# A change to a kernel

A Trainium2 kernel in raw Bass. Each change is traced through the code before it is run; then its result is given, and at the end why.

## The inputs

From the reference program:

~~~python
kernel_name = 'mk_decoder_preln_d2_seqx_r8_1dfb91'
~~~

The reference program's inputs, by name, type and shape:

~~~text
x: float32 [8, 128, 128]
ctx_1024: float32 [8, 128, 128]
mask_Bx1xSxS2_ik1: int32 [8, 1, 128, 128]
L0_attn_W_in: float32 [128, 128]
L0_attn_W_val: float32 [128, 128]
L0_attn_W_q: float32 [128, 128]
L0_attn_W_mix: float32 [4, 128]
L0_attn_W_rout: float32 [128, 128]
L0_attn_W_up: float32 [128, 128]
L0_attn_W_gate: float32 [128, 128]
L0_attn_W_down: float32 [128, 128]
L0_attn_logit_decay: float32 [4, 32]
L0_attn_initial_state: float32 [4, 32]
L0_xattn_Wq: float32 [128, 128]
L0_xattn_bq: float32 [128]
L0_xattn_Wk: float32 [128, 128]
L0_xattn_bk: float32 [128]
L0_xattn_Wv: float32 [128, 128]
L0_xattn_bv: float32 [128]
L0_xattn_Wo: float32 [128, 128]
L0_xattn_bo: float32 [128]
L0_ffn_router_w: float32 [16, 128]
L0_ffn_bias: float32 [16]
L0_ffn_gate_w: float32 [16, 128, 128]
L0_ffn_up_w: float32 [16, 128, 128]
L0_ffn_down_w: float32 [16, 128, 128]
L0_ffn_sh_gate_w: float32 [128, 256]
L0_ffn_sh_up_w: float32 [128, 256]
L0_ffn_sh_down_w: float32 [256, 128]
L1_attn_lt_w_in: float32 [384, 128]
L1_attn_lt_b_in: float32 [384]
L1_attn_lt_w_out: float32 [128, 128]
L1_attn_lt_b_out: float32 [128]
L1_attn_st_w_in: float32 [384, 128]
L1_attn_st_b_in: float32 [384]
L1_attn_st_w_out: float32 [128, 128]
L1_attn_st_b_out: float32 [128]
L1_attn_protos: float32 [8, 128]
L1_attn_fus_w: float32 [128, 256]
L1_attn_fus_b: float32 [128]
L1_ffn_centroids: float32 [8, 128]
L1_ffn_W1: float32 [8, 128, 512]
L1_ffn_b1: float32 [8, 512]
L1_ffn_W2: float32 [8, 512, 128]
L1_ffn_b2: float32 [8, 128]
~~~

## The kernel

This version passes the check below. Parts that the changes do not touch are left out, as marked.

~~~python
from contextlib import ExitStack
import concourse.bass as bass
from concourse import mybir
F32 = mybir.dt.float32
F16 = mybir.dt.float16
BF16 = mybir.dt.bfloat16
I32 = mybir.dt.int32
ALU = mybir.AluOpType
ACT = mybir.ActivationFunctionType
X = mybir.AxisListType.X
B, S, D = 8, 128, 128
H, HD = 16, 8
# ... lines 13 to 18 stand in the diff
RSQRT_BITS = float(0x5F3759DF)
LN_STEPS = 13
NS = 4
# ... lines 22 to 24 left out
SEGS = 8
# ... lines 26 to 29 left out
        self.kind, self.i, self.n, self.norm = kind, i, n, norm
def one(ap):
    return ap.rearrange("p a n -> p (a n)")
def program(nc, A, out):
    ctx = ExitStack()
    with ctx:
        def sb(name, shape, dt=F32):
            return ctx.enter_context(nc.sbuf_tensor(name, shape, dt))
        def pb(name, cols):
            return ctx.enter_context(nc.psum_tensor(name, [128, cols], F32))
        def sem(name):
            return ctx.enter_context(nc.semaphore(name))
# ... lines 42 to 50 left out
        halley = sb("halley", [128, HALF])
        rstd = sb("rstd", [128, HALF])
        ident = sb("ident", [128, 128])
# ... lines 54 to 69 stand in the diff
        b2_sb = sb("b2_sb", [E1, D])
        wg = sb("wg", [128, B * S])
        cand = sb("cand", [128, B * S])
        local_gate = sb("local_gate", [128, B * S])
        states = sb("states", [128, B * S])
# ... lines 75 to 78 left out
        ctxT = sb("ctxT", [128, 2, S])
        ctx_tok = sb("ctx_tok", [128, 2, D])
        mask_in = sb("mask_in", [128, 2, S], I32)
        qkv = sb("qkv", [128, 2, 3 * D])
        rope_c = sb("rope_c", [128, 2, 2 * D])
# ... lines 84 to 89 stand in the diff
        smax = sb("smax", [128, 2, H])
        probs = sb("probs", [128, 2, 2, 1024])
        p_hi = sb("p_hi", [128, 2, 2, 1024], F16)
        p_lo = sb("p_lo", [128, 2, 2, 1024], F16)
        rsum = sb("rsum", [128, 2, H])
        av_h = sb("av_h", [128, 2, H, HD])
# ... lines 96 to 98 left out
        longT = sb("longT", [128, 2, S])
        short = sb("short", [128, 2, D])
        shortT = sb("shortT", [128, 2, S])
        lone = sb("lone", [128, 2, 2])
        lone_x = sb("lone_x", [128, 2, D])
        seg_m = sb("seg_m", [128, 2, 4])
# ... lines 105 to 112 stand in the diff
        rstd_any = sb("rstd_any", [128, 2])
        sg = sb("sg", [128, B, E0])
# ... lines 115 to 137 left out
        sc = [pb("sc0", 1024), pb("sc1", 1024)]
        bk4, bk5, bk6, bk7 = (pb(f"bk{n}", 512) for n in (4, 5, 6, 7))
        bk7h = bk7[:, :].bitcast(F16)
# ... lines 141 to 143 left out
        ld_x, ld_wa, ld_wb, ld_const, ld_ctx_t, ld_ctx, ld_mask = (
            sem(n) for n in ("ld_x", "ld_wa", "ld_wb", "ld_const", "ld_ctx_t", "ld_ctx", "ld_mask"))
        wait_held = sem("wait_held")
        ld_w0 = [sem("ld_w0a"), sem("ld_w0b")]
        ld_w1 = [sem("ld_w1a"), sem("ld_w1b")]
        stored = sem("stored")
        ready, made = sem("ready"), sem("made")
        ln_step, xn_done, xnT_ps, xnT_sb, x_done, x_end = (
            sem(n) for n in ("ln_step", "xn_done", "xnT_ps", "xnT_sb", "x_done", "x_end"))
        a_mix_ps, a_mix, a_mixT, a_sub, a_exp, a_proj, a_sig, a_silu, a_upd, a_scan, a_upg, a_qs, a_rs, a_read, a_out = (
            sem("a_" + n) for n in ("mix_ps", "mix", "mixT", "sub", "exp", "proj", "sig", "silu", "upd", "scan",
                                    "upg", "qs", "rs", "read", "out"))
        qk_ps, v_ps, rope_m, rope_rd, qkv_sb, v_sb = (
            sem(n) for n in ("qk_ps", "v_ps", "rope_m", "rope_rd", "qkv_sb", "v_sb"))
        u_hi, u_lo, u_stack_ps, u_qkT, u_s, u_max, u_mhi, u_m, u_qm_ps, u_qmT = (
            sem("u_" + n) for n in ("hi", "lo", "stack_ps", "qkT", "s", "max", "mhi", "m", "qm_ps", "qmT"))
        u_st, u_exp, u_phi_a, u_phi_d, u_plo_d, u_plo_p, u_vhi, u_vlo, u_av, u_rsum, u_norm, u_ao = (
# ... lines 161 to 168 stand in the diff
        c_gu, c_silu, c_act, c_y, c_acc = (sem("c_" + n) for n in ("gu", "silu", "act", "y", "acc"))
        f_h, f_gelu, f_y, f_acc = (sem("f_" + n) for n in ("h", "gelu", "y", "acc"))
# ... lines 171 to 182 left out
        def segment(j):
            first = isinstance(j, int) and j == 0
            return Pair("segment", j, UNITS_D + 2 if first else UNITS_D + 6 * j, None)
# ... lines 186 to 191 stand in the diff
            return qkv[:, s, 0:D], qkv[:, s, D:2 * D], qkv[:, s, 2 * D:]
        def attention_b(engine, stage):
# ... lines 194 to 216 left out
        B_LT, B_ST, B_STO, B_FUS = 768, 1152, 1536, 1664
# ... lines 218 to 221 left out
        def _(sp):
            sp.dma_start(x_all[:, :, :], A["x"].rearrange("b s d -> s b d")).then_inc(ld_x, 16)
# ... lines 224 to 230 stand in the diff
            sp.dma_start(wd[:, :], A["wd"]).then_inc(ld_wb, 16)
            sp.dma_start(lt_bo[:, :], A["lt_bo"]).then_inc(ld_wb, 16)
            sp.dma_start(r_w[:, :], A["r_w"]).then_inc(ld_wb, 16)
            sp.dma_start(r_bias[:, :], A["r_bias"].partition_broadcast(128)).then_inc(ld_wb, 16)
            sp.dma_start(b2_sb[:, :], A["b2"]).then_inc(ld_wb, 16)
            def load_ctx_t(i):
                sp.dma_start(ctxT[:, :, :], A["ctx_t"][bass.ds(i, 1)].rearrange("a d b s -> (a d) b s")
                             if not isinstance(i, int) else A["ctx_t"][i]).then_inc(ld_ctx_t, 16)
            load_ctx_t(0)
            with sp.Fori(1, B // 2) as i:
                sp.wait_ge(v_ps, 2 * i)
                load_ctx_t(i)
            for e in range(2):
                sp.dma_start(w0[:, e, :], A["w0"][e]).then_inc(ld_w0[e], 16)
            with sp.Fori(1, E0ALL // 2) as p:
                for slot in range(2):
                    sp.wait_ge(c_y, 4 * p - 2 + 2 * slot)
                    sp.dma_start(w0[:, slot, :], A["w0"][bass.ds(2 * p + slot, 1)].rearrange("a d n -> (a d) n"))\
                      .then_inc(ld_w0[slot], 16)
            def load_pair(i):
                pick = (lambda a: a[i]) if isinstance(i, int) else (
                    lambda a: a[bass.ds(i, 1)].rearrange("a d b s -> (a d) b s"))
                sp.dma_start(ctx_tok[:, :, :], pick(A["ctx"])).then_inc(ld_ctx, 16)
                sp.dma_start(mask_in[:, :, :], pick(A["mask"])).then_inc(ld_mask, 16)
            load_pair(0)
            for e in range(2):
                sp.dma_start(w1[:, e, :], A["w1"][e]).then_inc(ld_w1[e], 16)
            with sp.Fori(1, B // 2) as i:
                sp.wait_ge(u_vlo, UNITS_D + 4 + 6 * i)
                load_pair(i)
            with sp.Fori(1, E1 // 2) as p:
                for slot in range(2):
                    sp.wait_ge(f_y, 4 * p - 2 + 2 * slot)
                    sp.dma_start(w1[:, slot, :], A["w1"][bass.ds(2 * p + slot, 1)].rearrange("a d n -> (a d) n"))\
                      .then_inc(ld_w1[slot], 16)
            sp.wait_ge(f_acc, 2 * E1)
            sp.dma_start(out.rearrange("b s d -> s b d"), x_all[:, :, :]).then_inc(stored, 16)
            sp.wait_ge(stored, 16)
        @block.gpsimd
        def _(pool):
# ... lines 271 to 284 stand in the diff
            heads = lambda a: a.rearrange("p (h c) -> p h c", c=HD)
            def stage(r, p, q, late=None):
                if q:
                    for s in range(2):
                        pool.wait_ge(u_phi_d, q.n + s + 1)
                        pool.tensor_tensor(p_lo[:, s, 1, :], probs[:, s, 1, :], p_hi[:, s, 1, :], ALU.subtract)\
                            .then_inc(u_plo_p, 1)
                if p:
                    for s in range(2):
                        _, _, v = parts(p, s)
                        pool.wait_ge(u_vhi, p.n + s + 1)
# ... lines 296 to 305 stand in the diff
            attention_b(pool, stage)
            attention_de(pool, stage)
        @block.scalar
        def _(act):
            def evac_xT(dst, src, count):
                act.wait_ge(xnT_ps, count)
                act.activation(dst, src, ACT.Copy).then_inc(xnT_sb, 1)
# ... lines 313 to 321 left out
            for k, (dst, banks) in enumerate(((cand, (bank_c, bank_d)), (local_gate, (bk4[:, :], bk5[:, :])))):
                for h in range(2):
                    act.wait_ge(a_proj, 3 + 2 * k + h)
                    act.activation(dst[:, h * 512:(h + 1) * 512], banks[h], ACT.Silu).then_inc(a_silu, 1)
# ... lines 326 to 329 left out
            def exps(n, s):
                for half in range(2):
                    act.wait_ge(u_st, 2 * n + half + 1)
                    act.activation(probs[:, s, half, :], sc[half][:, :], ACT.Exp, scale=HD ** -0.5).then_inc(u_exp, 1)
            def probs_high(n, s):
                act.wait_ge(u_exp, 2 * n + 1)
                act.activation(p_hi[:, s, 0, :], probs[:, s, 0, :], ACT.Copy).then_inc(u_phi_a, 1)
            def inputs(r):
                for s in range(2):
                    if r.kind != "given" and not (isinstance(r.n, int) and r.n == 0):
                        act.wait_ge(u_vlo, r.n)
                    if r.kind == "cross":
                        act.wait_ge(v_ps, r.n + s + 1)
                        act.activation(qkv[:, s, 2 * D:], bk6[:, 384:512], ACT.Copy).then_inc(v_sb, 1)
# ... lines 344 to 353 stand in the diff
            def stacks_m(n, s):
                act.wait_ge(u_qm_ps, n + 1)
                act.activation(qmT[:, s, :, :].rearrange("p a b -> p (a b)"), bk7h[:, 0:512], ACT.Copy)\
                   .then_inc(u_qmT, 1)
# ... lines 358 to 368 left out
            def stage(r, p, q, late=None):
                if q:
                    exps(q.n, 0)
                if late:
                    act.wait_ge(d_long_ps, late.i + 1)
                    act.activation(longT[:, :, :].rearrange("p s t -> p (s t)"), bk5[:, 0:256], ACT.Identity,
                                   bias=lt_bo[:, 0:1]).then_inc(d_long, 1)
# ... lines 376 to 380 left out
                if late:
                    act.wait_ge(d_shT_ps, late.i + 1)
                    act.activation(shortT[:, :, :].rearrange("p s t -> p (s t)"), bk5[:, 256:512], ACT.Copy)\
                       .then_inc(d_shT, 1)
# ... lines 385 to 393 left out
                    inputs(r)
                if p:
# ... lines 396 to 403 stand in the diff
            act.wait_ge(r_low, 1)
            act.activation(sg[:, :, :], sg[:, :, :], ACT.Exp, scale=-1.0)\
# ... lines 406 to 422 left out
            for h in range(2):
                act.wait_ge(gT_ps, h + 1)
                act.activation(gatesT[:, h * 512:(h + 1) * 512], (bk6, bk7)[h][0:E1, :], ACT.Copy).then_inc(gT_sb, 1)
            def gelu(n, k):
                slot = k // 2
                for fc in range(FC1):
                    act.wait_ge(f_h, 4 * n + fc + 1)
                    act.activation(hid[:, k % 2, fc, :], (bank_a, bank_b, bank_c, bank_d)[fc], ACT.Gelu,
                                   bias=w1[:, slot, 1024 + fc:1025 + fc]).then_inc(f_gelu, 1)
# ... lines 432 to 435 left out
        def _(pe):
            def transposes(dst, first, count, group):
                for k in range(count):
                    pe.wait_ge(xn_done, first + k + 1)
# ... lines 440 to 448 stand in the diff
            pe.wait_ge(ld_wa, 32)
            W = {name: wa[:, k * D:(k + 1) * D] for k, name in
                 enumerate(("in", "val", "gate", "q", "up", "rout", "down"))}
# ... lines 452 to 477 left out
            for h in range(2):
# ... lines 479 to 481 left out
                for b in range(HALF):
                    t = slice(h * 512 + b * 128, h * 512 + b * 128 + 128)
                    dst = (bk4, bk5)[h][:, b * 128:(b + 1) * 128]
# ... lines 485 to 487 left out
            def stack_T(p, q, s):
                n = p.n + s
                pe.wait_ge(u_lo, n + 1)
                if s == 1:
                    pe.wait_ge(u_qkT, n)
# ... lines 493 to 557 stand in the diff
                    pe.wait_ge(u_norm, n)
                for half in range(2):
                    if half == 0:
                        pe.wait_ge(u_plo_d, n + 1)
                    else:
                        pe.wait_ge(u_plo_p, n + 1)
                    for jj in range(2):
                        for g in range(G):
                            c = slice((jj * G + g) * 128, (jj * G + g + 1) * 128)
                            h = 4 * g + 2 * half + jj
                            pe.matmul(AV[:, h, :], p_hi[:, s, half, c], v_split[:, s, h, :], start=True, stop=False)
                            mm = pe.matmul(AV[:, h, :], p_lo[:, s, half, c], v_split[:, s, h, :],
                                           start=False, stop=True)
                mm.then_inc(u_av, 1)
# ... lines 572 to 578 left out
            def inputs(r, q):
                if q and r.kind != "given":
                    pe.wait_ge(u_norm, q.n + 2)
                if r.kind == "cross":
                    pe.wait_ge(ld_ctx_t, 16 * r.i + 16)
                    pe.wait_ge(xnT_sb, XT_B + r.i + 1)
                    for s in range(2):
# ... lines 586 to 597 left out
                        pe.matmul(bk6[:, 384:512], ctxT[:, s, :], wb[:, 4 * D:5 * D], start=False, stop=True,
                                  skip_group_check=True).then_inc(v_ps, 1)
                elif r.kind in ("long", "segment"):
                    at, bias, count = (0, B_LT, 4 * r.i) if r.kind == "long" else (3, B_ST, 4 * r.i + 2)
                    pe.wait_ge(xnT_sb, XT_D + r.i + 1)
                    for s in range(2):
                        if s == 1:
                            pe.wait_ge(qkv_sb, count + s)
                        add_bias(bk5[:, 0:384], bias, 384)
                        pe.matmul(bk5[:, 0:384], xnT[:, s * S:(s + 1) * S], wd[:, at * D:(at + 3) * D],
                                  start=False, stop=True, skip_group_check=True).then_inc(qk_ps, 1)
                        if r.kind == "segment":
                            mm = pe.matmul(bk6[:, 384 + 8 * s:392 + 8 * s], xnT[:, s * S:(s + 1) * S], wd[:, 10 * D:],
# ... lines 611 to 628 stand in the diff
                if late:
                    pe.wait_ge(x_done, OUT_D + late.i + 1)
                for s in range(2):
                    pe.wait_ge(u_ao, q.n + s + 1)
                    mm = pe.transpose(bk4[:, 256 + 128 * s:384 + 128 * s], ao[:, s, :], ident[:, :])
                mm.then_inc(aoT_ps, 1)
                if q.kind == "cross":
# ... lines 636 to 638 left out
                    for s in range(2):
                        add_bias(bk5[:, 128 * s:128 * s + 128], B_O, 128)
# ... lines 641 to 648 stand in the diff
                    dst = bk4[:, 128 * s:128 * s + 128]
                    add_bias(dst, B_STO, 128)
                    mm = pe.matmul(dst, aoT[:, 1, s, :], wd[:, 7 * D:8 * D], start=False, stop=True,
                                   skip_group_check=True)
                mm.then_inc(d_short_ps, 1)
            def late_transposes(late):
                pe.wait_ge(d_short, late.i + 1)
                pe.wait_ge(d_long, late.i + 1)
                for s in range(2):
                    mm = pe.transpose(bk5[:, 256 + 128 * s:384 + 128 * s], short[:, s, :], ident[:, :])
                mm.then_inc(d_shT_ps, 1)
            def late_fusion(late):
                pe.wait_ge(d_shT, late.i + 1)
                for s in range(2):
                    dst = bk4[:, 128 * s:128 * s + 128]
                    add_bias(dst, B_FUS, 128)
                    pe.matmul(dst, longT[:, s, :], wd[:, 8 * D:9 * D], start=False, stop=False,
                              skip_group_check=True)
                    mm = pe.matmul(dst, shortT[:, s, :], wd[:, 9 * D:10 * D], start=False, stop=True,
                                   skip_group_check=True)
                mm.then_inc(o_ps, 1)
            def stage(r, p, q, late=None):
# ... lines 671 to 677 stand in the diff
                    scores_T(q, 1)
                if late:
                    late_transposes(late)
                if p:
                    if p.kind == "given":
                        pe.wait_ge(e_mask, p.i + 1)
                    stack_T(p, q, 1)
# ... lines 685 to 696 stand in the diff
                    values(q.n + 1, 1)
# ... lines 698 to 710 stand in the diff
            transposes(bk5[:, :], XN_C + 4, 4, None)
            for b in range(B):
                if b % HALF == 0:
                    pe.wait_ge(xnT_sb, XT_C + b // HALF + 1)
                mm = pe.matmul(bk6[:, E0 * b:E0 * (b + 1)], xnT_all[:, b * S:(b + 1) * S], r_w[:, 0:E0],
# ... lines 716 to 804 left out
        def _(dve):
            def norm(first, count, group, at=0, any_valid=None):
# ... lines 807 to 835 left out
                if any_valid is not None:
                    dve.tensor_tensor(rstd_any[:, :], rstd[:, 0:2], mask_any[:, :, 1], ALU.mult).then_inc(e_q, 1)
                    dve.wait_ge(e_q, any_valid + 1)
                    scale = rstd_any
                for k in range(count):
                    dve.tensor_scalar(xn[:, at + k, :], seq(first + k), mv[:, k, 0:1], scale[:, k:k + 1],
                                      ALU.subtract, ALU.mult).then_inc(xn_done, 1)
# ... lines 843 to 845 left out
            norm(4, 4, 1)
            dve.wait_ge(ld_const, 48)
# ... lines 848 to 853 stand in the diff
            def step(op):
                steps[0] += 1
# ... lines 856 to 863 stand in the diff
            step(dve.tensor_reduce(mix_m[:, :], mix_e[:, :, :], X, ALU.add))
            step(dve.reciprocal(mix_m[:, :], mix_m[:, :]))
            step(dve.tensor_tensor(mix_e[:, :, :], mix_e[:, :, :], mix_m[:, :].unsqueeze(2).to_broadcast([128, B, NS]),
# ... lines 867 to 895 left out
            for h in range(2):
                xs = x_all[:, HALF * h:HALF * (h + 1), :].rearrange("p b d -> p (b d)")
                dve.wait_ge(a_out, h + 1)
                dve.tensor_tensor(xs, (bk4, bk5)[h][:, :], xs, ALU.add).then_inc(x_done, 1)
            dve.wait_ge(x_done, 2)
# ... lines 901 to 922 stand in the diff
                dve.tensor_copy(p_hi[:, s, 1, :], probs[:, s, 1, :]).then_inc(u_phi_d, 1)
                dve.wait_ge(u_phi_a, n + 1)
                dve.tensor_tensor(p_lo[:, s, 0, :], probs[:, s, 0, :], p_hi[:, s, 0, :], ALU.subtract)\
                   .then_inc(u_plo_d, 1)
            def normalise(n, s):
                r = rsum[:, s, :]
                dve.wait_ge(u_av, n + 1)
                dve.reciprocal(r, AV[:, :, 2 * HD]).then_inc(u_rsum, 1)
                dve.wait_ge(u_rsum, n + 1)
                wide = r.unsqueeze(2).to_broadcast([128, H, HD])
                dve.tensor_tensor(av_h[:, s, :, :], AV[:, :, 0:HD], wide, ALU.mult)
                dve.tensor_tensor(av_l[:, s, :, :], AV[:, :, HD:2 * HD], wide, ALU.mult).then_inc(u_norm, 1)
                dve.wait_ge(u_norm, n + 1)
                dve.tensor_tensor(heads_of(ao[:, s, :]), av_h[:, s, :, :], av_l[:, s, :, :], ALU.add).then_inc(u_ao, 1)
            def rotate(p):
                for s in range(2):
# ... lines 939 to 943 left out
                    dve.tensor_tensor(qkv[:, s, 0:2 * D], rope_c[:, s, :], rope_s[:, s, :], ALU.add).then_inc(rope_m, 1)
            def inputs_segment(p):
                i = p.i
                logits = bk6[:, 384:400].rearrange("p (s e) -> p s e", s=2)
                each = lambda a: a.unsqueeze(2).to_broadcast([128, 2, SEGS])
                falling = small[:, 0:SEGS].unsqueeze(1).to_broadcast([128, 2, SEGS])
                dve.wait_ge(d_seg_ps, i + 1)
                dve.tensor_reduce(seg_m[:, :, 0], logits, X, ALU.max).then_inc(d_lx, 1)
                dve.wait_ge(d_lx, 9 * i + 1)
                dve.tensor_tensor(seg_c[:, :, :], logits, each(seg_m[:, :, 0]), ALU.is_equal).then_inc(d_lx, 1)
                dve.wait_ge(d_lx, 9 * i + 2)
                dve.tensor_tensor(seg_c[:, :, :], seg_c[:, :, :], falling, ALU.mult).then_inc(d_lx, 1)
# ... lines 956 to 965 stand in the diff
                dve.wait_ge(d_cnt_ps, i + 1)
                dve.tensor_tensor(seg_cnt[:, :, :], in_each, onehot[:, :, :], ALU.mult).then_inc(d_lx, 1)
                dve.wait_ge(d_lx, 9 * i + 6)
                dve.tensor_reduce(seg_m[:, :, 2], seg_cnt[:, :, :], X, ALU.add).then_inc(d_lx, 1)
            def alone(p):
                i = p.i
                dve.wait_ge(d_lx, 9 * i + 7)
                dve.tensor_scalar(lone[:, :, 0], seg_m[:, :, 2], 1.0, None, ALU.is_equal)
                dve.tensor_scalar(lone[:, :, 1], seg_m[:, :, 2], 1.0, None, ALU.not_equal).then_inc(d_lx, 1)
                dve.wait_ge(d_lx, 9 * i + 8)
                for s in range(2):
                    op = dve.tensor_scalar(lone_x[:, s, :], xn[:, s, :], lone[:, s, 0:1], None, ALU.mult)
                op.then_inc(d_lx, 1)
            def inputs_given(p):
                i = p.i
                dve.wait_ge(ld_mask, 16 * i + 16)
                dve.tensor_scalar(masked[:, :, :], mask_in[:, :, :], 0, None, ALU.is_equal).then_inc(e_any, 1)
                dve.wait_ge(e_any, 3 * i + 1)
                dve.tensor_reduce(mask_any[:, :, 0], masked[:, :, :], X, ALU.min).then_inc(e_any, 1)
                dve.wait_ge(e_any, 3 * i + 2)
                dve.tensor_scalar(mask_any[:, :, 1], mask_any[:, :, 0], 0.0, None, ALU.is_equal).then_inc(e_any, 1)
                dve.wait_ge(e_any, 3 * i + 3)
# ... lines 988 to 990 left out
                op.then_inc(e_mask, 1)
            def outputs(q):
                if q.kind == "cross":
                    dve.wait_ge(o_ps, q.i + 1)
                    dve.tensor_tensor(both(q.i), of_pair(bk5), both(q.i), ALU.add).then_inc(x_done, 1)
                elif q.kind == "given":
                    for s in range(2):
                        dve.wait_ge(u_ao, q.n + s + 1)
                        dve.tensor_tensor(seq(2 * q.i + s), ao[:, s, :], seq(2 * q.i + s), ALU.add).then_inc(x_end, 1)
# ... lines 1000 to 1003 left out
            def stage(r, p, q, late=None):
# ... lines 1005 to 1010 left out
                if late:
                    dve.wait_ge(d_short_ps, late.i + 1)
                    for s in range(2):
                        op = dve.scalar_tensor_tensor(short[:, s, :], bk4[:, 128 * s:128 * s + 128], lone[:, s, 1:2],
                                                      lone_x[:, s, :], ALU.mult, ALU.add)
                    op.then_inc(d_short, 1)
                if p and p.kind == "segment":
                    if late:
                        dve.wait_ge(d_short, late.i + 1)
                    alone(p)
# ... lines 1021 to 1037 stand in the diff
                        if p.kind == "cross":
                            dve.wait_ge(v_sb, p.n + s + 1)
                        dve.tensor_copy(v_split[:, s, :, 0:HD], heads_of(v)).then_inc(u_vhi, 1)
                if r and r.kind == "cross":
                    rotate(r)
                if r and r.kind == "segment":
# ... lines 1044 to 1051 left out
                if r:
                    for s in range(2):
                        if r.kind == "cross":
                            dve.wait_ge(rope_m, r.n + s + 1)
                        elif r.kind == "given":
                            dve.wait_ge(xn_done, XN_D + 2 * r.norm + s + 1)
                        else:
                            dve.wait_ge(qkv_sb, 4 * r.i + (2 if r.kind == "segment" else 0) + s + 1)
# ... lines 1060 to 1067 stand in the diff
            norm(0, 4, LN_C)
            dve.wait_ge(xnT_ps, XT_C + 1)
            norm(4, 4, LN_C + 1)
# ... lines 1071 to 1077 left out
            def top(k, values, rest, width):
# ... lines 1079 to 1176 left out
            wide = wsum[:, :].unsqueeze(2).to_broadcast([128, B, E1])
            dve.tensor_tensor(gates1[:, :, :], s1, wide, ALU.mult).then_inc(r_step, 2)
# ... lines 1179 to 1189 left out
def kernel(**inputs):
# ... lines 1191 to 1196 left out
    L1, R1 = "L1_attn_", "L1_ffn_"
    feature = np.arange(D)
    partner = feature // HD * HD + (feature + HD // 2) % HD
    inv = 1.0 / 10000.0 ** (np.arange(0, HD, 2, dtype=np.float32) / np.float32(HD))
# ... lines 1201 to 1206 stand in the diff
    down = np.concatenate([a[R0 + "down_w"], a[R0 + "sh_down_w"].reshape(2, 128, D)])
    fus = T(L1 + "fus_w")
    arrays = {
        "x": a["x"],
        "ctx": pairs(a["ctx_1024"]),
# ... lines 1212 to 1218 stand in the diff
        "decay": np.stack([a[L0 + "logit_decay"].ravel(), a[L0 + "initial_state"].ravel()], axis=1),
        "wb": np.concatenate([T(X0 + "Wq"), T(X0 + "Wq")[:, partner], T(X0 + "Wk"), T(X0 + "Wk")[:, partner],
                              T(X0 + "Wv"), T(X0 + "Wo")], axis=1),
        "rope": np.concatenate([cos, cos, sin, sin], axis=1),
        "wd": np.concatenate([T(L1 + "lt_w_in"), T(L1 + "st_w_in"), T(L1 + "lt_w_out"), T(L1 + "st_w_out"),
# ... lines 1224 to 1230 stand in the diff
        "b2": a[R1 + "b2"],
        "w0": np.concatenate([gate, up, down], axis=2),
        "w1": np.concatenate([a[R1 + "W1"], a[R1 + "W2"].reshape(E1, FC1, 128, D).transpose(0, 2, 1, 3)
                              .reshape(E1, 128, FC1 * D), a[R1 + "b1"].reshape(E1, FC1, 128).transpose(0, 2, 1)], axis=2),
# ... lines 1235 to 1244 left out
~~~

## The check

Each version is built for the chip and then run in the instruction-level simulator with its race detector on. The run must end, and the outputs must be finite and agree with the reference within bounds. A version can fail by a data race, a semaphore race, a deadlock, NaN or inf, wrong values, a read of memory that it has not written, or a refusal by the build. The simulator fills memory that was never written with NaN and refuses most reads of bytes that still belong to an earlier tile. The race detector takes semaphore waits and drains, with what follows from them, as order. Queue order serves between TensorE's matmuls and transposes, except in the row-tile case below; on another engine it does not order a compute instruction's write after an earlier compute instruction's read, whatever the distance. It also counts as data races, when nothing orders them, two engines on one PSUM bank and 32-partition quadrant, reads included; two matmuls from different row tiles of one tiling mode into one bank and quadrant; and two Pool instructions in which different Q7 cores both read or both write the same 16 partitions, the cores being counted from each operand's start partition. A wait on an engine's compute instruction covers its earlier compute instructions. Most reads of SBUF or PSUM bytes last written under another tensor's name are refused, padding included.

## Change 1, to the kernel above

~~~diff
--- before.py
+++ after.py
@@ -13,6 +13,7 @@
 G, J = 4, 4
 SLOT = 32
 SPLIT_ROWS = 24
+BITS = 6
 MAX_SCALE = 256.0
 BIG = float(2 ** 100)
 EPS = 1e-5
@@ -54,16 +55,17 @@
         ident_h = sb("ident_h", [128, 128], F16)
         ident_b = sb("ident_b", [128, 128], BF16)
         ones_f = sb("ones_f", [128, 128])
-        ones_h = sb("ones_h", [1, 128], F16)
+        ones_h = sb("ones_h", [2, 128], F16)
         rope = sb("rope", [128, 512])
-        small = sb("small", [128, 24])
+        small = sb("small", [128, 24 + 2 * BITS * SEGS])
         wa = sb("wa", [128, 7 * D + NS])
         decay_in = sb("decay_in", [128, 2])
         wb = sb("wb", [128, 6 * D])
         wd = sb("wd", [128, 10 * D + SEGS])
-        bias_in = sb("bias_in", [1, 2176])
-        bias_hi = sb("bias_hi", [1, 2176], F16)
-        bias_lo = sb("bias_lo", [1, 2176], F16)
+        bias_in = sb("bias_in", [2, 2176])
+        bias_hi = sb("bias_hi", [2, 2176], F16)
+        bias_lo = sb("bias_lo", [2, 2176], F16)
+        bias = sb("bias", [2, 2176], F16)
         lt_bo = sb("lt_bo", [128, 1])
         r_w = sb("r_w", [128, E0 + E1])
         r_bias = sb("r_bias", [128, E0])
@@ -84,6 +86,8 @@
         rope_s = sb("rope_s", [128, 2, 2 * D])
         q_stack = sb("q_stack", [128, 2, H * SLOT], F16)
         k_stack = sb("k_stack", [128, 2, H * SLOT], F16)
+        q_seg = sb("q_seg", [128, 2, H * SLOT], F16)
+        k_seg = sb("k_seg", [128, 2, H * SLOT], F16)
         v_split = sb("v_split", [128, 2, H, 2 * HD + 1], F16)
         qkT = sb("qkT", [128, 2, 8, S], F16)
         qmT = sb("qmT", [128, 2, G, S], F16)
@@ -105,8 +109,8 @@
         seg_c = sb("seg_c", [128, 2, SEGS])
         onehot = sb("onehot", [128, 2, SEGS])
         seg_cnt = sb("seg_cnt", [128, 2, SEGS])
-        seg_ab = sb("seg_ab", [128, 2, 2, 128], BF16)
-        segT = sb("segT", [128, 2, 2, S], BF16)
+        seg_code = sb("seg_code", [128, 2, 2 * BITS, SEGS])
+        seg_bits = sb("seg_bits", [128, 2, 2 * BITS])
         masked = sb("masked", [128, 2, S])
         mask_any = sb("mask_any", [128, 2, 2])
         mask_b = sb("mask_b", [128, 2, S], BF16)
@@ -161,8 +165,8 @@
             sem("u_" + n) for n in ("st", "exp", "phi_a", "phi_d", "plo_d", "plo_p", "vhi", "vlo", "av", "rsum",
                                     "norm", "ao"))
         aoT_ps, aoT_sb, o_ps = (sem(n) for n in ("aoT_ps", "aoT_sb", "o_ps"))
-        d_seg_ps, d_seg, d_cnt_ps, d_ab, d_segT_ps, d_segT, d_long_ps, d_long, d_short_ps, d_lx, d_short, d_shT_ps, d_shT, e_mask, e_q, e_any = (
-            sem(n) for n in ("d_seg_ps", "d_seg", "d_cnt_ps", "d_ab", "d_segT_ps", "d_segT", "d_long_ps", "d_long",
+        d_seg_ps, d_onehot, d_bits_m, d_bits, d_cnt_ps, d_long_ps, d_long, d_short_ps, d_lx, d_short, d_shT_ps, d_shT, e_mask, e_q, e_any = (
+            sem(n) for n in ("d_seg_ps", "d_onehot", "d_bits_m", "d_bits", "d_cnt_ps", "d_long_ps", "d_long",
                              "d_short_ps", "d_lx", "d_short", "d_shT_ps", "d_shT", "e_mask", "e_q", "e_any"))
         r_ps, r_low, r_exp, r_step, gT_ps, gT_sb, b2_ps, b2_add = (
             sem(n) for n in ("r_ps", "r_low", "r_exp", "r_step", "gT_ps", "gT_sb", "b2_ps", "b2_add"))
@@ -186,6 +190,8 @@
         def given(j):
             last = isinstance(j, int) and j == B // 2 - 1
             return Pair("given", j, UNITS_D + 22 if last else UNITS_D + 8 + 6 * j, 7 if last else 2 * j + 2)
+        def stacks_of(p):
+            return (q_seg, k_seg, SPLIT_ROWS + BITS) if p.kind == "segment" else (q_stack, k_stack, SPLIT_ROWS)
         def parts(p, s):
             if p.kind == "given":
                 return xn[:, 2 + s, :], ctx_tok[:, s, :], ctx_tok[:, s, :]
@@ -224,7 +230,7 @@
             sp.dma_start(ident[:, :], A["ident"]).then_inc(ld_const, 16)
             sp.dma_start(wa[:, :], A["wa"]).then_inc(ld_wa, 16)
             sp.dma_start(decay_in[:, :], A["decay"]).then_inc(ld_wa, 16)
-            sp.dma_start(bias_in[:, :], A["bias"]).then_inc(ld_const, 16)
+            sp.dma_start(bias_in[:, :], A["bias"].partition_broadcast(2)).then_inc(ld_const, 16)
             sp.dma_start(small[:, :], A["small"]).then_inc(ld_const, 16)
             sp.dma_start(wb[:, :], A["wb"]).then_inc(ld_wb, 16)
             sp.dma_start(rope[:, :], A["rope"]).then_inc(ld_wb, 16)
@@ -271,14 +277,13 @@
             pool.memset(ones_f[:, :], 1.0).then_inc(ready, 1)
             pool.memset(ones_h[:, :], 1.0)
             pool.memset(q_stack[:, :, :], 0.0)
+            pool.memset(q_seg[:, :, :], 0.0)
             pool.memset(k_stack[:, :, :], 0.0).then_inc(ready, 1)
             pool.memset(v_split[:, :, :, 2 * HD:], 1.0)
             pool.memset(ranked[:, :, E0:], SENTINEL)
             pool.memset(ranked1[:, :, E1:], SENTINEL)
             pool.memset(comb[:, E0:, :], 1.0)
-            pool.memset(seg_ab[:, :, :, SEGS + 1:], 0.0)
-            pool.memset(seg_ab[:, :, 0, SEGS:SEGS + 1], 1.0)
-            pool.memset(seg_ab[:, :, 1, SEGS:SEGS + 1], -BIG)
+            pool.memset(k_seg[:, :, :].rearrange("p s (h c) -> p s h c", c=SLOT)[:, :, :, 30:32], MAX_SCALE)
             pool.wait_ge(ready, 2)
             pool.memset(k_stack[:, :, :].rearrange("p s (h c) -> p s h c", c=SLOT)[:, :, :, 24:26], MAX_SCALE)\
                 .then_inc(ready, 1)
@@ -296,10 +301,11 @@
                         pool.tensor_tensor(v_split[:, s, :, HD:2 * HD], heads(v), v_split[:, s, :, 0:HD],
                                            ALU.subtract).then_inc(u_vlo, 1)
                 if r:
+                    q_all, k_all, _ = stacks_of(r)
                     for s in range(2):
                         qq, kk, _ = parts(r, s)
-                        qs = q_stack[:, s, :].rearrange("p (h c) -> p h c", c=SLOT)
-                        ks = k_stack[:, s, :].rearrange("p (h c) -> p h c", c=SLOT)
+                        qs = q_all[:, s, :].rearrange("p (h c) -> p h c", c=SLOT)
+                        ks = k_all[:, s, :].rearrange("p (h c) -> p h c", c=SLOT)
                         pool.wait_ge(u_hi, r.n + s + 1)
                         pool.tensor_tensor(qs[:, :, 16:24], heads(qq), qs[:, :, 0:8], ALU.subtract)
                         pool.tensor_tensor(ks[:, :, 8:16], heads(kk), ks[:, :, 0:8], ALU.subtract).then_inc(u_lo, 1)
@@ -344,10 +350,6 @@
                     elif r.kind != "given":
                         act.wait_ge(qk_ps, 8 + 4 * r.i + (2 if r.kind == "segment" else 0) + s + 1)
                         act.activation(qkv[:, s, :], bk5[:, 0:384], ACT.Copy).then_inc(qkv_sb, 1)
-            def segments(r):
-                act.wait_ge(d_segT_ps, r.i + 1)
-                act.activation(segT[:, :, :, :].rearrange("p s a t -> p (s a t)"),
-                               bk7h[:, 0:512].bitcast(BF16), ACT.Copy).then_inc(d_segT, 1)
             def stacks(n, s):
                 act.wait_ge(u_stack_ps, n + 1)
                 act.activation(qkT[:, s, :, :].rearrange("p a b -> p (a b)"), bk7h, ACT.Copy).then_inc(u_qkT, 1)
@@ -396,8 +398,6 @@
                     stacks_m(p.n + 1, 1)
                 if q:
                     outputs(q)
-                if r and r.kind == "segment":
-                    segments(r)
             attention_b(act, stage)
             evac_xT(xnT_all[:, 0:512], bk4[:, :], XT_C + 1)
             evac_xT(xnT_all[:, 512:1024], bk5[:, :], XT_C + 2)
@@ -440,9 +440,7 @@
                     mm = pe.transpose(dst[:, k * 128:(k + 1) * 128], xn[:, k, :], ident[:, :])
                 mm.then_inc(xnT_ps, 1)
             def add_bias(dst, at, width):
-                pe.matmul(dst, ones_h[:, :], bias_hi[:, at:at + width], start=True, stop=True)
-                return pe.matmul(dst, ones_h[:, :], bias_lo[:, at:at + width], start=False, stop=True,
-                                 skip_group_check=True)
+                pe.matmul(dst, ones_h[:, :], bias[:, at:at + width], start=True, stop=True)
             pe.wait_ge(ld_const, 48)
             transposes(bk4[:, :], 0, 4, 0)
             transposes(bk5[:, :], 4, 4, 1)
@@ -493,65 +491,61 @@
                 elif q:
                     pe.wait_ge(u_qmT, q.n + 2)
                 if s == 0 and p.kind == "segment":
-                    pe.wait_ge(d_segT, p.i + 1)
+                    pe.wait_ge(d_bits, p.i + 1)
+                q_all, k_all, _ = stacks_of(p)
                 for g in range(G):
-                    pe.transpose(bk7h[:, g * 128:(g + 1) * 128], q_stack[:, s, g * 128:(g + 1) * 128], ident_h[:, :])
+                    pe.transpose(bk7h[:, g * 128:(g + 1) * 128], q_all[:, s, g * 128:(g + 1) * 128], ident_h[:, :])
                 for g in range(G):
-                    mm = pe.transpose(bk7h[:, 512 + g * 128:640 + g * 128], k_stack[:, s, g * 128:(g + 1) * 128],
+                    mm = pe.transpose(bk7h[:, 512 + g * 128:640 + g * 128], k_all[:, s, g * 128:(g + 1) * 128],
                                       ident_h[:, :])
                 mm.then_inc(u_stack_ps, 1)
-            def mask_pass(dst, s, mask, swap):
+            def mask_pass(dst, s, swap):
                 wide = dst.rearrange("p (g q) -> p g q", g=G)
-                if mask == "segment":
-                    pe.matmul(wide, segT[:, s, 0, :], segT[:, s, 1:2, :].to_broadcast([128, G, S]),
+                if swap:
+                    pe.matmul(wide, mask_b[:, s, :], ident_b[:, :].unsqueeze(1).to_broadcast([128, G, S]),
                               start=True, stop=True)
                 else:
-                    eye = ident_b[:, :].unsqueeze(1).to_broadcast([128, G, S])
-                    bias = mask_b[:, s, :]
-                    if swap:
-                        pe.matmul(wide, bias, eye, start=True, stop=True)
-                    else:
-                        pe.matmul(wide, ident_b[:, :], mask_b[:, s:s + 1, :].to_broadcast([128, G, S]),
-                                  start=True, stop=True)
+                    pe.matmul(wide, ident_b[:, :], mask_b[:, s:s + 1, :].to_broadcast([128, G, S]),
+                              start=True, stop=True)
             def heads(s, half, rows, stationary, moving, mask, swap):
                 if mask:
                     for jj in range(2):
-                        mask_pass(sc[half][:, jj * 512:(jj + 1) * 512], s, mask, swap)
+                        mask_pass(sc[half][:, jj * 512:(jj + 1) * 512], s, swap)
                 for g in range(G):
                     for jj in range(2):
                         r = slice(32 * (2 * half + jj), 32 * (2 * half + jj) + rows)
                         mm = pe.matmul(sc[half][:, jj * 512 + g * 128:jj * 512 + (g + 1) * 128],
                                        stationary(r, g), moving(r, g), start=not mask, stop=True,
-                                       skip_group_check=bool(mask))
+                                       skip_group_check=mask)
                 return mm
             def scores(p, q, s):
                 n = p.n + s
-                mask = p.kind if p.kind in ("segment", "given") else None
+                rows = SPLIT_ROWS + BITS if p.kind == "segment" else SPLIT_ROWS
                 pe.wait_ge(u_qkT, n + 1)
                 for half in range(2):
                     if s == 1:
                         pe.wait_ge(u_max, 2 * n - 1 + half)
                     elif q:
                         pe.wait_ge(u_exp, 2 * q.n + 3 + half)
-                    heads(s, half, SPLIT_ROWS, lambda r, g: qkT[r, s, g, :], lambda r, g: qkT[r, s, 4 + g, :],
-                          mask, False).then_inc(u_s, 1)
-            def stack_maxima(n, s):
+                    heads(s, half, rows, lambda r, g: qkT[r, s, g, :], lambda r, g: qkT[r, s, 4 + g, :],
+                          p.kind == "given", False).then_inc(u_s, 1)
+            def stack_maxima(p, s):
+                n, q_all = p.n + s, stacks_of(p)[0]
                 pe.wait_ge(u_m, n + 1)
                 if s == 1:
                     pe.wait_ge(u_qmT, n)
                 for g in range(G):
-                    mm = pe.transpose(bk7h[:, g * 128:(g + 1) * 128], q_stack[:, s, g * 128:(g + 1) * 128],
+                    mm = pe.transpose(bk7h[:, g * 128:(g + 1) * 128], q_all[:, s, g * 128:(g + 1) * 128],
                                       ident_h[:, :])
                 mm.then_inc(u_qm_ps, 1)
             def scores_T(q, s):
                 n = q.n + s
-                mask = q.kind if q.kind in ("segment", "given") else None
                 pe.wait_ge(u_qmT, n + 1)
                 for half in range(2):
                     if s == 1:
                         pe.wait_ge(u_exp, 2 * n - 1 + half)
                     heads(s, half, SLOT, lambda r, g: qkT[r, s, 4 + g, :], lambda r, g: qmT[r, s, g, :],
-                          mask, True).then_inc(u_st, 1)
+                          q.kind == "given", True).then_inc(u_st, 1)
             def values(n, s):
                 pe.wait_ge(u_vlo, n + 1)
                 if s == 1:
@@ -611,18 +605,12 @@
                                            start=True, stop=True)
                     if r.kind == "segment":
                         mm.then_inc(d_seg_ps, 1)
-            def segments(r, p):
-                pe.wait_ge(d_ab, r.i + 1)
+            def segments(r):
+                pe.wait_ge(d_onehot, r.i + 1)
                 for s in range(2):
                     mm = pe.matmul(bk6[:, 400 + 8 * s:408 + 8 * s], ones_f[:, :], onehot[:, s, :],
                                    start=True, stop=True)
                 mm.then_inc(d_cnt_ps, 1)
-                pe.wait_ge(u_qmT, p.n + 2)
-                for s in range(2):
-                    for k in range(2):
-                        mm = pe.transpose(bk7h[:, 256 * s + 128 * k:256 * s + 128 * k + 128].bitcast(BF16),
-                                          seg_ab[:, s, k, :], ident_b[:, :])
-                mm.then_inc(d_segT_ps, 1)
             def outputs(r, q, late):
                 if q.kind == "given":
                     return
@@ -641,8 +629,10 @@
                         mm = pe.matmul(bk5[:, 128 * s:128 * s + 128], aoT[:, 0, s, :], wb[:, 5 * D:], start=False,
                                        stop=True, skip_group_check=True)
                     mm.then_inc(o_ps, 1)
-            def late_projections(late):
+            def late_projections(late, p):
                 pe.wait_ge(aoT_sb, AO_D + 2 * late.i + 2)
+                if p:
+                    pe.wait_ge(qkv_sb, 4 * p.i + 4)
                 pe.matmul(bk5[:, 0:256], wd[:, 6 * D:7 * D], aoT[:, 0, :, :].rearrange("p s t -> p (s t)"),
                           start=True, stop=True).then_inc(d_long_ps, 1)
                 for s in range(2):
@@ -671,7 +661,7 @@
                 if q:
                     scores_T(q, 0)
                 if late:
-                    late_projections(late)
+                    late_projections(late, p)
                 if p:
                     stack_T(p, q, 0)
                 if q:
@@ -685,12 +675,11 @@
                     scores(p, q, 0)
                 if late:
                     late_fusion(late)
+                if q:
+                    values(q.n, 0)
                 if p:
                     scores(p, q, 1)
-                if q:
-                    values(q.n, 0)
-                if p:
-                    stack_maxima(p.n, 0)
+                    stack_maxima(p, 0)
                 if r:
                     normed(r)
                 if q:
@@ -698,13 +687,13 @@
                 if r:
                     inputs(r, q)
                 if p:
-                    stack_maxima(p.n + 1, 1)
+                    stack_maxima(p, 1)
                 if q:
                     outputs(r, q, late)
                 if r and r.kind == "segment":
-                    segments(r, p)
+                    segments(r)
             pe.wait_ge(ready, 3)
-            pe.wait_ge(made, 2)
+            pe.wait_ge(made, 4)
             pe.wait_ge(ld_wb, 7 * 16)
             attention_b(pe, stage)
             transposes(bk4[:, :], XN_C, 4, None)
@@ -848,6 +837,8 @@
             dve.tensor_copy(ident_h[:, :], ident[:, :])
             dve.tensor_copy(ident_b[:, :], ident[:, :])
             dve.tensor_copy(bias_hi[:, :], bias_in[:, :]).then_inc(made, 1)
+            dve.wait_ge(made, 1)
+            dve.tensor_tensor(bias_lo[:, :], bias_in[:, :], bias_hi[:, :], ALU.subtract).then_inc(made, 1)
             mix = bk6[:, 0:B * NS].rearrange("p (b n) -> p b n", b=B)
             dve.wait_ge(a_mix_ps, 1)
             steps = [0]
@@ -856,8 +847,11 @@
                 op.then_inc(a_scan, 1)
                 dve.wait_ge(a_scan, steps[0])
             step(dve.tensor_reduce(mix_m[:, :], mix, X, ALU.max))
-            dve.wait_ge(made, 1)
-            dve.tensor_tensor(bias_lo[:, :], bias_in[:, :], bias_hi[:, :], ALU.subtract).then_inc(made, 1)
+            dve.wait_ge(made, 2)
+            dve.tensor_scalar(bias_lo[:, :], bias_lo[:, :], ident[0:2, 1:2], None, ALU.mult).then_inc(made, 1)
+            dve.wait_ge(made, 3)
+            dve.scalar_tensor_tensor(bias[:, :], bias_hi[:, :], ident[0:2, 0:1], bias_lo[:, :], ALU.mult, ALU.add)\
+               .then_inc(made, 1)
             dve.tensor_tensor(mix_e[:, :, :], mix, mix_m[:, :].unsqueeze(2).to_broadcast([128, B, NS]), ALU.subtract)\
                .then_inc(a_sub, 1)
             dve.wait_ge(a_exp, 1)
@@ -901,22 +895,24 @@
             heads_of = lambda a: a.rearrange("p (h c) -> p h c", c=HD)
             def split_high(p, s):
                 q, k, _ = parts(p, s)
-                qs = q_stack[:, s, :].rearrange("p (h a c) -> p h a c", a=4, c=HD)
-                ks = k_stack[:, s, :].rearrange("p (h a c) -> p h a c", a=4, c=HD)
+                q_all, k_all, _ = stacks_of(p)
+                qs = q_all[:, s, :].rearrange("p (h a c) -> p h a c", a=4, c=HD)
+                ks = k_all[:, s, :].rearrange("p (h a c) -> p h a c", a=4, c=HD)
                 twice = lambda a: heads_of(a).unsqueeze(2).to_broadcast([128, H, 2, HD])
                 dve.tensor_copy(qs[:, :, 0:2, :], twice(q))
                 dve.tensor_copy(ks[:, :, 0:3:2, :], twice(k)).then_inc(u_hi, 1)
-            def maxima(n, s):
+            def maxima(p, s):
+                n, (q_all, _, top) = p.n + s, stacks_of(p)
                 for half in range(2):
                     dve.wait_ge(u_s, 2 * n + half + 1)
                     dve.tensor_reduce(smax[:, s, 8 * half:8 * half + 8],
                                       sc[half][:, :].rearrange("p (h k) -> p h k", k=S), X, ALU.max).then_inc(u_max, 1)
-                slots = q_stack[:, s, :].rearrange("p (g j c) -> p g j c", g=G, c=SLOT)
+                slots = q_all[:, s, :].rearrange("p (g j c) -> p g j c", g=G, c=SLOT)
                 m = smax[:, s, :].rearrange("p (j g) -> p g j", j=J)
                 dve.wait_ge(u_max, 2 * n + 2)
-                dve.tensor_scalar(slots[:, :, :, 24], m, -1.0 / MAX_SCALE, None, ALU.mult).then_inc(u_mhi, 1)
+                dve.tensor_scalar(slots[:, :, :, top], m, -1.0 / MAX_SCALE, None, ALU.mult).then_inc(u_mhi, 1)
                 dve.wait_ge(u_mhi, n + 1)
-                dve.scalar_tensor_tensor(slots[:, :, :, 25], m, -1.0 / MAX_SCALE, slots[:, :, :, 24],
+                dve.scalar_tensor_tensor(slots[:, :, :, top + 1], m, -1.0 / MAX_SCALE, slots[:, :, :, top],
                                          ALU.mult, ALU.subtract).then_inc(u_m, 1)
             def probs_parts(n, s):
                 dve.wait_ge(u_exp, 2 * n + 2)
@@ -956,10 +952,24 @@
                 dve.wait_ge(d_lx, 9 * i + 3)
                 dve.tensor_reduce(seg_m[:, :, 1], seg_c[:, :, :], X, ALU.max).then_inc(d_lx, 1)
                 dve.wait_ge(d_lx, 9 * i + 4)
-                dve.tensor_tensor(onehot[:, :, :], seg_c[:, :, :], each(seg_m[:, :, 1]), ALU.is_equal).then_inc(d_lx, 1)
+                dve.tensor_tensor(onehot[:, :, :], seg_c[:, :, :], each(seg_m[:, :, 1]), ALU.is_equal).then_inc(d_onehot, 1)
+                dve.wait_ge(d_onehot, i + 1)
+                code = small[:, 24:].rearrange("p (c e) -> p c e", e=SEGS)
+                for s in range(2):
+                    op = dve.tensor_tensor(seg_code[:, s, :, :], code,
+                                           onehot[:, s:s + 1, :].to_broadcast([128, 2 * BITS, SEGS]), ALU.mult)
+                op.then_inc(d_lx, 1)
                 dve.wait_ge(d_lx, 9 * i + 5)
-                dve.tensor_copy(seg_ab[:, :, 0, 0:SEGS], onehot[:, :, :])
-                dve.tensor_scalar(seg_ab[:, :, 1, 0:SEGS], onehot[:, :, :], BIG, None, ALU.mult).then_inc(d_ab, 1)
+                dve.tensor_reduce(seg_bits[:, :, :].rearrange("p s c -> p (s c)"),
+                                  seg_code[:, :, :, :].rearrange("p s c e -> p (s c) e"), X, ALU.add).then_inc(d_bits_m, 1)
+            def segment_rows(p):
+                dve.wait_ge(d_bits_m, p.i + 1)
+                for k, stack in enumerate((q_seg, k_seg)):
+                    for s in range(2):
+                        row = stack[:, s, :].rearrange("p (h c) -> p h c", c=SLOT)[:, :, SPLIT_ROWS:SPLIT_ROWS + BITS]
+                        op = dve.tensor_copy(row, seg_bits[:, s:s + 1, k * BITS:(k + 1) * BITS]
+                                             .to_broadcast([128, H, BITS]))
+                op.then_inc(d_bits, 1)
             def counts(p):
                 i = p.i
                 in_each = bk6[:, 400:416].rearrange("p (s e) -> p s e", s=2)
@@ -1021,17 +1031,17 @@
                 if q:
                     probs_parts(q.n, 0)
                 if p:
-                    maxima(p.n, 0)
+                    maxima(p, 0)
                 if late:
                     dve.wait_ge(o_ps, OUT_B + late.i + 1)
                     dve.tensor_tensor(both(late.i), of_pair(bk4), both(late.i), ALU.add).then_inc(x_done, 1)
                 if q:
                     probs_parts(q.n + 1, 1)
+                    normalise(q.n, 0)
                 if p:
-                    maxima(p.n + 1, 1)
-                if q:
-                    for s in range(2):
-                        normalise(q.n + s, s)
+                    maxima(p, 1)
+                if q:
+                    normalise(q.n + 1, 1)
                 if p:
                     for s in range(2):
                         _, _, v = parts(p, s)
@@ -1060,8 +1070,10 @@
                         if not (isinstance(r.n, int) and r.n == 0):
                             dve.wait_ge(u_qm_ps, r.n)
                         split_high(r, s)
+                    if r.kind == "segment":
+                        segment_rows(r)
             dve.wait_ge(ready, 3)
-            dve.wait_ge(made, 2)
+            dve.wait_ge(made, 4)
             dve.wait_ge(ld_wb, 7 * 16)
             attention_b(dve, stage)
             dve.wait_ge(x_done, 2 + B // 2)
@@ -1201,6 +1213,8 @@
     angle = np.arange(S, dtype=np.float32)[:, None] * np.tile(inv.astype(np.float32), 2 * H)[None, :]
     sign = np.where(feature % HD < HD // 2, -1.0, 1.0).astype(np.float32)
     cos, sin = np.cos(angle).astype(np.float32), (np.sin(angle) * sign).astype(np.float32)
+    bits = np.array([[n >> k & 1 for n in range(SEGS)] for k in range(3)])
+    code = 65504 * np.concatenate([np.stack([bits, 1 - bits], 1), -np.stack([1 - bits, bits], 1)]).reshape(-1, SEGS)
     pairs = lambda t: np.ascontiguousarray(t.reshape(B // 2, 2, 128, 128).transpose(0, 2, 1, 3))
     gate = np.concatenate([a[R0 + "gate_w"], a[R0 + "sh_gate_w"].reshape(D, 2, 128).transpose(1, 0, 2)])
     up = np.concatenate([a[R0 + "up_w"], a[R0 + "sh_up_w"].reshape(D, 2, 128).transpose(1, 0, 2)])
@@ -1212,7 +1226,7 @@
         "ctx_t": pairs(a["ctx_1024"].transpose(0, 2, 1)),
         "mask": pairs(a["mask_Bx1xSxS2_ik1"][:, 0]),
         "ident": np.eye(128, dtype=np.float32),
-        "small": np.tile(np.concatenate([np.arange(8, 0, -1), np.tril(np.ones((4, 4)), -1).ravel()])
+        "small": np.tile(np.concatenate([np.arange(8, 0, -1), np.tril(np.ones((4, 4)), -1).ravel(), code.ravel()])
                          .astype(np.float32), (128, 1)),
         "wa": np.concatenate([T(L0 + n) for n in ("W_in", "W_val", "W_gate", "W_q", "W_up", "W_rout", "W_down",
                                                   "W_mix")], axis=1),
@@ -1224,7 +1238,7 @@
                               fus[:D], fus[D:], T(L1 + "protos")], axis=1),
         "bias": np.concatenate([a[X0 + "bq"], a[X0 + "bk"], a[X0 + "bq"][partner], a[X0 + "bk"][partner],
                                 a[X0 + "bv"], a[X0 + "bo"], a[L1 + "lt_b_in"], a[L1 + "st_b_in"],
-                                a[L1 + "st_b_out"], a[L1 + "fus_b"], np.zeros(384, np.float32)])[None, :],
+                                a[L1 + "st_b_out"], a[L1 + "fus_b"], np.zeros(384, np.float32)]),
         "lt_bo": a[L1 + "lt_b_out"][:, None],
         "r_w": np.concatenate([T(R0 + "router_w"), T(R1 + "centroids")], axis=1),
         "r_bias": a[R0 + "bias"],
~~~

### Trace

1. Hunks in order.
   - `BITS = 6`.
   - Buffers: `ones_h` and the bias buffers get 2 partitions; new `bias`, `q_seg`, `k_seg`, `seg_code`, `seg_bits`; `seg_ab` and `segT` go; `small` becomes 120 wide.
   - Semaphores: `d_onehot`, `d_bits_m`, `d_bits` replace `d_seg`, `d_ab`, `d_segT_ps`, `d_segT`.
   - `stacks_of`; bias DMA broadcast to 2 partitions.
   - Pool: memsets of `q_seg` and `k_seg`; low parts go through `stacks_of`.
   - ACT: `segments` removed.
   - PE: one-matmul `add_bias`, `mask_pass` for given only, rows 30 for segment, `segments` without bk7h, a `qkv_sb` wait in `late_projections`, `values(q.n, 0)` before `scores(p, q, 1)`, `made` 4.
   - DVE: bias steps, `maxima(p, s)`, code rows, `segment_rows`, `normalise` split around `maxima(p, 1)`.
   - Host: `code`, 1-D bias.

2. Bias. Are `hi` and `lo` placed correctly? `bias_hi` raises `made` to 1 and `bias_lo` to 2. After waiting for 2, `bias_lo` is multiplied by `ident[0:2, 1:2]`, which is 0 on partition 0 and 1 on partition 1 (3). After waiting for 3, `bias = bias_hi * ident[0:2, 0:1] + bias_lo` (4). Row 0 is hi and row 1 is lo. `ones_h` [2,128] sums both with K=2, equal to the old two matmuls. Every RAW on DVE has a wait, and PE waits for 4. `ident` and `bias_in` come under `ld_const` 48. The fp32 pointer scalar beside fp16 data is allowed: the Trainium skill's vector page says a [P,1] operand is read at its own dtype.

3. `add_bias` now returns None. Is its result used? Every printed call discards it. The calls in lines 586-597 are left out and not judged. The same holds for other uses of `small` and `ones_h`.

4. Code arithmetic. `bits` is 3x8; each stack is (3,2,8), concatenated to (6,2,8) and reshaped to 12x8 = 96 values, so 24 + 96 = 120, matching `small`. q gets (b, 1-b) and k gets (-(1-b), -b), each times 65504. Equal segments give exactly 0; each differing bit gives -65504², about -4.3e9. 65504 is finite in fp16. A query's own key shares its segment, so the row maximum is ordinary and the other segments exponentiate to 0. No inf arises, and in-segment scores are unaltered.

5. Are all 32 columns of each segment slot written? `q_seg` is memset whole. `k_seg`: 0:8 and 16:24 by `split_high` (`0:3:2`), 8:16 by Pool, 24:30 by `segment_rows`, 30:32 by memset. The memset precedes the Pool instruction raising `ready` to 3, and PE and DVE wait for 3. `stack_T` waits `u_lo` and, for s = 0, `d_bits` p.i+1, raised by the last of the four copies. All bytes are present before the transposes.

6. First scores use 30 rows, so q columns 30:31, still zero or stale, are excluded. `maxima` writes `top` = 30 and 31, `stack_maxima(p, s)` transposes `q_seg`, and `scores_T` uses 32 rows with k columns 30:31 = 256. For the other kinds top = 24 and `k_stack` 24:26 = 256. The slices at 32*(2*half+jj) stay inside one row tile, and each bank jj of `sc[half]` takes one row tile.

7. WAR on the new stacks. Does `segment_rows` overwrite what PE still reads? It follows `split_high`, which waits `u_qm_ps` >= r.n; that covers every earlier `stack_maxima` and the transposes queued before it. `maxima` writes columns 30:31 after `u_s`, which follows `u_qkT` and hence `stack_T`. Pool writes q columns 16:24 and k columns 8:16, and `segment_rows` 24:30, disjoint bytes.

8. `d_lx` count: 1 max, 2 equal, 3 falling, 4 max, 5 `seg_code`, 6 `seg_cnt`, 7 reduce, 8 `lone`, 9 `lone_x`. Nine per pair is kept, for i = 0 and i = 3 alike. `seg_code` waits `d_onehot` i+1 and its reduction waits 9i+5. `seg_code` is rewritten only after `segment_rows` has waited `d_bits_m`. `seg_bits` is rewritten after the path `d_bits` → `stack_T` → `u_qkT` → `u_s` → the wait in `maxima`.

9. bk6 counts. PE writes bk6[400:416] after `d_onehot`, behind both DVE reads of the logits. DVE reads the counts after `d_cnt_ps`. The next `values` writes bk6: is the count read finished? `alone(p)` needs 9i+7, so `counts` must precede it on DVE. `alone` precedes `probs_parts(q.n, 0)`, whose `u_plo_d` PE awaits in `values`. Ordered.

10. Moved `values(q.n, 0)` and `normalise`. Take q.n = n. PE: `scores(p,q,0)`, fusion, `values(n,0)`, `scores(p,q,1)`. `values(n,0)` needs `u_plo_d` n+1 and `u_plo_p` n+1, both from work at the head of the DVE and Pool stages. DVE runs `probs_parts(n+1,1)` first, fed by `scores_T(q,1)`, already issued; then `normalise(n,0)` gets `u_av` n+1. `maxima(p,1)` needs `scores(p,q,1)`, which needs `u_max` from `maxima(p,0)`, done earlier on DVE. `values(n+1,1)` waits `u_norm` n+1, given by `normalise(n,0)`. No cycle.

11. Could `values(n,0)` meet an old reader of bk6? The previous `normalise` is earlier on DVE than the `u_plo_d` it waits for. ACT's V copy precedes `exps(n,0)`, whose `u_exp` DVE waits for. `ao`: earlier PE transposes are covered by `u_av`, earlier DVE reads by the `u_rsum` and `u_norm` self-waits.

12. Removed PE waits. The old `u_qmT` p.n+2 at the end of `segments` also covered ACT's `inputs(r)` copy from bk5, which precedes `stacks_m(p.n + 1, 1)`. The next stage's `late_projections` writes bk5[0:256]. Does the new wait replace it, and can it be met? Counts are long 4i+1, 4i+2 and segment 4i+3, 4i+4. From the unit numbers given 0 is +8, segment 1 is +6 and long 1 would be +4. With norm 2 after late 0, late 0 falls with p = segment 1 and needs 8, the total once segment 1 was r in the preceding stage. The middle late 1 with p = segment 2 needs 12, likewise reached; late 3 has no p. A late stage with p = long would wait for a count produced later in the stage, but `alone`'s guard (`p.kind == "segment"` with `late`) fits the segment pairing. `attention_de` itself is left out.

13. bk7h: does `stack_T` still wait for ACT's last read? `pe.wait_ge(u_qmT, q.n + 2)` is there, and q is the former p. bk4 in `late_projections` still follows `aoT_sb`.

14. Space: +4096 (two stacks), +4352 (`bias`), +768, +96, +384, -2048 = +7648 bytes per partition. The total cannot be formed because allocations are left out.

15. Weighing. No printed line gives a fault. The riskiest access is the bk5 write in `late_projections`, closed by `pe.wait_ge(qkv_sb, 4 * p.i + 4)`; next is the earlier `values(q.n, 0)`, closed by `u_plo_d`. Residual risk lies in unprinted callers of `add_bias` and in SBUF space. The forecast is a pass.

Verdict before the run: it passes the check (chance of passing: 82 in 100).

### Result

The version passed the check.

## Why change 1 passed

A near version failed with a data race:

~~~text
PsumBankConflict: PSUM bank conflict (core 0): PE WRITE(bk5) and the earlier Activation READ(bk5) both use PSUM bank 5, partitions 0-31, and nothing orders them: the earlier instruction is Activation instruction #181 and engine PE is only synchronized with Activation instructions through #180.
Prior Instruction I-854 : ACT Activation wait:S[qk_ps]>=R[Activation_tmp_851] out=[dt.float32@qkv_set+384:[[768, 128], [1, 384]]] in=[dt.float32@bk5_set:[[512, 128], [1, 384]], 0, 1, 0] func=ActivationFunctionType.Copy  update:S[qkv_sb]++1
[cut]
~~~

From that version to this one:

~~~diff
--- before.py
+++ after.py
@@ -630,6 +630,8 @@
                                        stop=True, skip_group_check=True)
                     mm.then_inc(o_ps, 1)
-            def late_projections(late):
+            def late_projections(late, p):
                 pe.wait_ge(aoT_sb, AO_D + 2 * late.i + 2)
+                if p:
+                    pe.wait_ge(qkv_sb, 4 * p.i + 4)
                 pe.matmul(bk5[:, 0:256], wd[:, 6 * D:7 * D], aoT[:, 0, :, :].rearrange("p s t -> p (s t)"),
                           start=True, stop=True).then_inc(d_long_ps, 1)
@@ -660,5 +662,5 @@
                     scores_T(q, 0)
                 if late:
-                    late_projections(late)
+                    late_projections(late, p)
                 if p:
                     stack_T(p, q, 0)
~~~

The easiest place to break is PSUM bank 5 between ACT and PE. ACT copies the segment inputs out of it with `act.activation(qkv[:, s, :], bk5[:, 0:384], ACT.Copy).then_inc(qkv_sb, 1)`; in the next stage `late_projections` writes `bk5[:, 0:256]`.

Before the change, PE's `segments(r, p)` held `pe.wait_ge(u_qmT, p.n + 2)`, ahead of its last transposes. ACT raises that count in `stacks_m(p.n + 1, 1)`, after `inputs(r)`, so the wait covered the copy. The change removes that wait with the bk7h transposes.

The new `pe.wait_ge(qkv_sb, 4 * p.i + 4)` restores the order: the second segment copy of pair `p.i` brings the count to 4i+4. It adds no cycle, because that copy belongs to the stage before, where p was r.

The near version lacks these lines. Its message names PE's write of bk5 against ACT's earlier read, instruction #181 (I-854, the copy that increments `qkv_sb`), with PE synchronized only through #180. The write's instruction is not printed; `late_projections` is likely, since the two versions differ only there.

The deciding rule is in the message and the PSUM page of the Trainium skill: two engines on one bank and quadrant must be ordered, reads included, and the page gives this as a hardware error.

The trace in hindsight. The forecast was right. Step 12 decided it: it found the removed `u_qmT` wait, the ACT copy it covered and the `qkv_sb` wait that replaces it. Step 11 says "The previous `normalise` is earlier on DVE than the `u_plo_d` it waits for", which holds for `values(q.n, 0)`, the call it treats; for s = 1 the previous `normalise(q.n, 0)` comes after `probs_parts(q.n + 1, 1)` on DVE, and `pe.wait_ge(u_norm, n)` in `values` gives the order instead. Step 14's sum, 9696 - 2048, is 7648 and correct. Steps 3, 12 and 14 rest partly on left-out lines: callers of `add_bias`, the body of `attention_de`, and the allocations. The pass settles those doubts for the simulator: the build found space, and no printed or unprinted `add_bias` call broke.

To carry over. When a block with a wait is removed from one engine's queue, list every earlier access of another engine that the wait also ordered, especially reads of a PSUM bank that is written next, and find the wait that now covers each.
